# Ordering between the end of weight generation and the pair-multiply loop on the tensor engine

A Trainium2 kernel in raw Bass, reviewed for correctness before it was run.

## The reference

~~~python
import numpy as np
import jax
import jax.numpy as jnp
def _softmax(x, axis=-1):
    return jax.nn.softmax(x, axis=axis)
def _gelu(x):
    return jax.nn.gelu(x, approximate=True)
def _silu(x):
    return jax.nn.silu(x)
def _sigmoid(x):
    return jax.nn.sigmoid(x)
def _layernorm(x, axis=-1, eps=1e-05):
    m = jnp.mean(x, axis=axis, keepdims=True)
    v = jnp.var(x, axis=axis, keepdims=True)
    return (x - m) / jnp.sqrt(v + eps)
def _scatter_add(tgt, idx, src, axis=0):
    return tgt.at[idx].add(src)
def _segment_sum(src, seg, n):
    return jax.ops.segment_sum(src, seg, n)
kernel_name = 'mk_cond_resid_d1_seqx_r4_7cbe75'
def setup_inputs(seed: int=0):
    np.random.seed(seed)
    _w = jnp.asarray
    def _rec_inputs():
        import jax
        import jax.numpy as jnp
        _rk = jax.random.key(seed)
        x = 7.22e-05 + 1 * jax.random.normal(jax.random.fold_in(_rk, 1), (32, 256, 256), jnp.float32)
        _lenS = 256 - jax.random.randint(jax.random.fold_in(_rk, 7), (32,), 0, max(1, 256 // 4) + 1, jnp.int32)
        _lenS2 = 256 - jax.random.randint(jax.random.fold_in(_rk, 8), (32,), 0, max(1, 256 // 4) + 1, jnp.int32)
        cond_8 = jax.random.uniform(jax.random.fold_in(_rk, 11), (32, 8), jnp.float32, 0.0, 0.999837)
        return (x, cond_8)
    x, cond_8 = _rec_inputs()
    def _L0_cond_setup():
        import jax, jax.numpy as jnp
        import numpy as np
        key = jax.random.key(seed)
        k1, k2, k3, k4, k5 = jax.random.split(key, 5)
        B, N, T, O, G = (32, 64, 256, 256, 8)
        x = jax.random.normal(k1, (B, N, T), dtype=jnp.float32)
        y = jax.random.uniform(k2, (B, G), dtype=jnp.float32)
        weight = jax.random.normal(k3, (G, O, T), dtype=jnp.float32) * (1.0 / np.sqrt(T))
        mask = jax.random.uniform(k4, (O, T), dtype=jnp.float32)
        bias = jax.random.normal(k5, (O,), dtype=jnp.float32)
        return {'x': x, 'y': y, 'weight': weight, 'mask': mask, 'bias': bias}
    _L0_cond_all = _L0_cond_setup()
    _L0_cond_in = {k: v for k, v in _L0_cond_all.items() if k in ('weight', 'mask', 'bias')}
    del _L0_cond_all
    return {'x': x, 'cond_8': cond_8, 'L0_cond_weight': _L0_cond_in['weight'], 'L0_cond_mask': _L0_cond_in['mask'], 'L0_cond_bias': _L0_cond_in['bias']}
def reference(x, cond_8, L0_cond_weight, L0_cond_mask, L0_cond_bias):
    import jax
    import jax.numpy as jnp
    def _L0_cond_ref(x, y, weight, mask, bias):
        import jax, jax.numpy as jnp
        import numpy as np
        masked_w = weight * mask[None, :, :]
        w_bot = jnp.einsum('bg,got->bot', y, masked_w)
        return jnp.einsum('bnt,bot->bno', x, w_bot) + bias
    x = x + _L0_cond_ref(x, cond_8, L0_cond_weight, L0_cond_mask, L0_cond_bias)
    return x
_drawn_inputs = setup_inputs
def setup_inputs(seed=0):
    import zlib
    import numpy as np
    out = dict(_drawn_inputs(seed))
    spreads = {}
    factors = {}
    for name, (base, spread) in spreads.items():
        noise = np.random.default_rng([zlib.crc32(name.encode()), seed]).standard_normal(out[name].shape)
        drawn = base * np.exp(spread * noise) if base else spread * noise
        out[name] = jnp.asarray(drawn.astype(out[name].dtype))
    for name, factor in factors.items():
        out[name] = (out[name] * factor).astype(out[name].dtype)
    return out
~~~

## The kernel before

This version read memory that it had not written, or went out of bounds:

~~~text
RuntimeError: Attempt to read data for sbuf tensor w_lo (id: 7) accessed memory that's partially uninitialized
~~~

~~~python
from contextlib import ExitStack
import concourse.bass as bass
from concourse import mybir
P = 128
F32 = mybir.dt.float32
F32R = mybir.dt.float32r
ALU = mybir.AluOpType
ACT = mybir.ActivationFunctionType
AX_X = mybir.AxisListType.X
BANK = 512
XS = 4
CH = 2
def conditional_residual(nc, x, cond, weight, mask, bias, out):
    B, N, T = x.shape
    G, O, _ = weight.shape
    R = P // G
    Q = O // R
    KC = T // P
    J = N // P
    PAIRS = B // 2
    CHUNKS = Q // CH
    GEN = CHUNKS * KC
    PAIR = 2 * J * T
    assert O == N == T and B * R == BANK and CH * BANK == PAIR == KC * BANK and J * O == BANK
    assert PAIRS % XS == 0 and CHUNKS % 2 == 0 and CHUNKS >= 4
    x_dram = x.rearrange("(i b) (p j) t -> i p b (j t)", b=2, j=J)
    out_dram = out.rearrange("(i b) (p j) o -> i p b (j o)", b=2, j=J)
    weight_dram = weight.rearrange("g (r q) t -> (g r) (q t)", q=Q)
    mask_dram = mask.rearrange("(r q) t -> r (q t)", q=Q)
    with ExitStack() as ctx:
        def sb(name, shape, dt=F32):
            return ctx.enter_context(nc.sbuf_tensor(name, shape, dt))
        def psum(name, shape):
            return ctx.enter_context(nc.psum_tensor(name, shape, F32))
        def sem(name):
            return ctx.enter_context(nc.semaphore(name))
        w_hi = sb("w_hi", [P, KC, B, Q, R], F32R)
        w_lo = sb("w_lo", [P, KC, B, Q, R], F32R)
        mw_hi = sb("mw_hi", [P, 2, CH, T], F32R)
        mw_lo = sb("mw_lo", [P, 2, CH, T], F32R)
        y_hi = sb("y_hi", [P, B, R], F32R)
        y_lo = sb("y_lo", [P, B, R], F32R)
        x_ring = sb("x_ring", [P, XS, PAIR])
        out_ring = sb("out_ring", [P, XS, PAIR])
        xt_hi = sb("xt_hi", [P, XS, KC, 2, J, P], F32R)
        xt_lo = sb("xt_lo", [P, XS, KC, 2, J, P], F32R)
        bias_rows = sb("bias_rows", [P, O])
        ident = sb("ident", [P, P])
        cond_rows = sb("cond_rows", [B, G])
        cond_wide = sb("cond_wide", [B, G, R])
        diag = sb("diag", [P, R])
        yt_hi = sb("yt_hi", [P, B], F32R)
        yt_lo = sb("yt_lo", [P, B])
        transposes = psum("transposes", [P, 2, PAIR])
        products = psum("products", [P, 2, PAIR])
        cond_loaded = sem("cond_loaded")
        bias_loaded = sem("bias_loaded")
        ident_zeroed = sem("ident_zeroed")
        ident_ready = sem("ident_ready")
        cond_widened = sem("cond_widened")
        yt_ready = sem("yt_ready")
        yt_hi_ready = sem("yt_hi_ready")
        y_parts_ready = sem("y_parts_ready")
        y_ready = sem("y_ready")
        stage_loaded = [sem(f"stage_loaded{s}") for s in range(XS)]
        masked = sem("masked")
        mw_hi_ready = sem("mw_hi_ready")
        mw_lo_ready = sem("mw_lo_ready")
        x_loaded = [sem(f"x_loaded{s}") for s in range(XS)]
        transposed = sem("transposed")
        xt_hi_ready = sem("xt_hi_ready")
        xt_lo_ready = sem("xt_lo_ready")
        x_biased = sem("x_biased")
        products_ready = sem("products_ready")
        w_hi_ready = sem("w_hi_ready")
        evacuated = sem("evacuated")
        stored = [sem(f"stored{s}") for s in range(XS)]
        block = ctx.enter_context(nc.Block())
        def stage(slot):
            whole = out_ring[:, slot, :].rearrange("p (w f) -> p w f", w=2)
            return whole[:, 0, :], whole[:, 1, :]
        @block.sync
        def _(sp):
            def load_chunk(c):
                raw, masks = stage(c % XS)
                if c >= XS:
                    sp.wait_ge(mw_lo_ready, c - XS + 1)
                cols = slice(c * CH * T, (c + 1) * CH * T)
                sp.dma_start(raw, weight_dram[:, cols]).then_inc(stage_loaded[c % XS], 16)
                for g in range(G):
                    sp.dma_start(masks[g * R:(g + 1) * R, :], mask_dram[:, cols]).then_inc(stage_loaded[c % XS], 16)
            def load_pair(i, slot):
                sp.dma_start(x_ring[:, slot, :].rearrange("p (b f) -> p b f", b=2),
                             x_dram[i]).then_inc(x_loaded[slot], 16)
            sp.dma_start(cond_rows[:], cond).then_inc(cond_loaded, 16)
            load_chunk(0)
            load_chunk(1)
            load_pair(0, 0)
            load_chunk(2)
            load_pair(1, 1)
            sp.dma_start(bias_rows[:], bias.rearrange("(a o) -> a o", a=1).broadcast_to([P, O])).then_inc(bias_loaded, 16)
            load_chunk(3)
            for c in range(XS, CHUNKS):
                load_chunk(c)
            load_pair(2, 2)
            load_pair(3, 3)
            def finish_pair(r, s, more):
                i = r * XS + s
                sp.wait_ge(evacuated, GEN + i + 1)
                sp.dma_start(out_dram[i], out_ring[:, s, :].rearrange("p (b f) -> p b f", b=2)).then_inc(stored[s], 16)
                if more:
                    load_pair(i + XS, s)
            with sp.Fori(0, PAIRS // XS - 1) as r:
                for s in range(XS):
                    finish_pair(r, s, True)
            for s in range(XS):
                finish_pair(PAIRS // XS - 1, s, False)
            for s in range(XS):
                sp.wait_ge(stored[s], 16 * (PAIRS // XS))
        @block.gpsimd
        def _(pool):
            nc.gpsimd.memset(ident[:], 0.0).then_inc(ident_zeroed, 1)
            pool.wait_ge(ident_zeroed, 1)
            nc.gpsimd.affine_select(out=ident[:], in_=ident[:], compare_op=ALU.not_equal, fill=1.0, base=0,
                                    pattern=[[-1, P]], channel_multiplier=1).then_inc(ident_ready, 1)
            def mask_chunk(c):
                raw, masks = stage(c % XS)
                pool.wait_ge(stage_loaded[c % XS], 16 * (1 + G) * (c // XS + 1))
                nc.gpsimd.tensor_tensor(raw, raw, masks, ALU.mult).then_inc(masked, 1)
            def low_chunk(c):
                raw, _ = stage(c % XS)
                pool.wait_ge(mw_hi_ready, c + 1)
                if c >= 2:
                    pool.wait_ge(products_ready, KC * (c - 1))
                nc.gpsimd.tensor_tensor(mw_lo[:, c % 2].rearrange("p q t -> p (q t)"), raw,
                                        mw_hi[:, c % 2].rearrange("p q t -> p (q t)").bitcast(F32),
                                        ALU.subtract).then_inc(mw_lo_ready, 1)
            mask_chunk(0)
            for c in range(CHUNKS):
                if c + 1 < CHUNKS:
                    mask_chunk(c + 1)
                low_chunk(c)
            pool.wait_ge(bias_loaded, 16)
            def add_bias(r, s):
                pool.wait_ge(transposed, r * XS + s + 1)
                rows = x_ring[:, s, :].rearrange("p (a o) -> p a o", o=O)
                nc.gpsimd.tensor_tensor(rows, rows, bias_rows[:].unsqueeze(1).broadcast_to([P, 2 * J, O]),
                                        ALU.add).then_inc(x_biased, 1)
            with pool.Fori(0, PAIRS // XS) as r:
                for s in range(XS):
                    add_bias(r, s)
        @block.tensor
        def _(pe):
            def transpose_pair(i, s, landed):
                pe.wait_ge(x_loaded[s % XS], landed)
                if not isinstance(i, int) or i >= 2:
                    pe.wait_ge(xt_lo_ready, i - 1)
                for k in range(KC):
                    for b in range(2):
                        for j in range(J):
                            src = x_ring[:, s % XS, :].rearrange("p (b j t) -> p b j t", b=2, j=J)
                            dst = transposes[:, s % 2, :].rearrange("p (k b j n) -> p k b j n", k=KC, b=2, j=J)
                            last = nc.tensor.transpose(dst[:, k, b, j, :], src[:, b, j, k * P:(k + 1) * P], ident[:])
                last.then_inc(transposed, 1)
            def weigh_chunk(c):
                pe.wait_ge(mw_hi_ready, c + 1)
                pe.wait_ge(mw_lo_ready, c + 1)
                for k in range(KC):
                    if c >= 1:
                        pe.wait_ge(evacuated, KC * (c - 1) + k + 1)
                    for q in range(CH):
                        high = mw_hi[:, c % 2, q, k * P:(k + 1) * P]
                        low = mw_lo[:, c % 2, q, k * P:(k + 1) * P]
                        dst = products[:, k, q * BANK:(q + 1) * BANK]
                        ym, yl = (y[:].rearrange("p b r -> p (b r)") for y in (y_hi, y_lo))
                        nc.tensor.matmul(dst, high, ym, start=True, stop=False)
                        nc.tensor.matmul(dst, high, yl, start=False, stop=False)
                        last = nc.tensor.matmul(dst, low, ym, start=False, stop=True)
                    last.then_inc(products_ready, 1)
            def multiply_pair(i, s):
                pe.wait_ge(xt_lo_ready, i + 1)
                pe.wait_ge(evacuated, GEN + i - 1 if not isinstance(i, int) or i >= 1 else GEN)
                for b in range(2):
                    for j in range(J):
                        dst = products[:, s % 2, (b * J + j) * O:(b * J + j + 1) * O]
                        for k in range(KC):
                            high, low = xt_hi[:, s, k, b, j, :], xt_lo[:, s, k, b, j, :]
                            wh, wl = (w[:, k, 2 * i + b].rearrange("p q r -> p (q r)") for w in (w_hi, w_lo))
                            nc.tensor.matmul(dst, high, wh, start=(k == 0), stop=False)
                            nc.tensor.matmul(dst, high, wl, start=False, stop=False)
                            last = nc.tensor.matmul(dst, low, wh, start=False, stop=(k == KC - 1))
                last.then_inc(products_ready, 1)
            pe.wait_ge(ident_ready, 1)
            pe.wait_ge(cond_widened, 1)
            nc.tensor.transpose(transposes[:, 1, 0:B], cond_wide[:].rearrange("b g r -> b (g r)"),
                                ident[0:B, 0:B]).then_inc(yt_ready, 1)
            pe.wait_ge(y_ready, 2)
            weigh_chunk(0)
            weigh_chunk(1)
            transpose_pair(0, 0, 16)
            weigh_chunk(2)
            transpose_pair(1, 1, 16)
            for c in range(3, CHUNKS):
                weigh_chunk(c)
            with pe.Fori(0, PAIRS // XS - 1) as r:
                for s in range(XS):
                    i = r * XS + s
                    transpose_pair(i + 2, s + 2, 16 * (r + (s + 2) // XS + 1))
                    multiply_pair(i, s)
            r = PAIRS // XS - 1
            for s in range(XS):
                i = r * XS + s
                if i + 2 < PAIRS:
                    transpose_pair(i + 2, s + 2, 16 * (r + 1))
                multiply_pair(i, s)
        @block.scalar
        def _(act):
            act.wait_ge(yt_ready, 1)
            nc.scalar.copy(yt_hi[:], transposes[:, 1, 0:B]).then_inc(yt_hi_ready, 1)
            def high_chunk(c):
                raw, _ = stage(c % XS)
                act.wait_ge(masked, c + 1)
                if c >= 2:
                    act.wait_ge(products_ready, KC * (c - 1))
                nc.scalar.copy(mw_hi[:, c % 2].rearrange("p q t -> p (q t)"), raw).then_inc(mw_hi_ready, 1)
            def high_weights(c):
                for k in range(KC):
                    act.wait_ge(products_ready, KC * c + k + 1)
                    nc.scalar.copy(w_hi[:, k, :, CH * c:CH * (c + 1), :].rearrange("p b q r -> p q b r"),
                                   products[:, k, :].rearrange("p (q b r) -> p q b r", q=CH, r=R)
                                   ).then_inc(w_hi_ready, 1)
            def high_pair(i, s):
                act.wait_ge(transposed, i + 1)
                if not isinstance(i, int) or i >= XS:
                    act.wait_ge(products_ready, GEN + i - XS + 1)
                nc.scalar.copy(xt_hi[:, s % XS].rearrange("p k b j n -> p (k b j n)"),
                               transposes[:, s % 2, :]).then_inc(xt_hi_ready, 1)
            high_chunk(0)
            high_chunk(1)
            for c in range(CHUNKS):
                high_weights(c)
                if c + 2 < CHUNKS:
                    high_chunk(c + 2)
                if c in (1, 2):
                    high_pair(c - 1, c - 1)
            with act.Fori(0, PAIRS // XS - 1) as r:
                for s in range(XS):
                    high_pair(r * XS + s + 2, s + 2)
            r = PAIRS // XS - 1
            for s in range(XS - 2):
                high_pair(r * XS + s + 2, s + 2)
        @block.vector
        def _(dve):
            dve.wait_ge(cond_loaded, 16)
            nc.vector.tensor_copy(cond_wide[:], cond_rows[:].unsqueeze(2).broadcast_to([B, G, R])).then_inc(cond_widened, 1)
            dve.wait_ge(ident_ready, 1)
            nc.vector.tensor_reduce(diag[:], ident[:].rearrange("p (g r) -> p r g", r=R), axis=AX_X,
                                    op=ALU.add).then_inc(y_parts_ready, 1)
            dve.wait_ge(yt_hi_ready, 1)
            nc.vector.tensor_tensor(yt_lo[:], transposes[:, 1, 0:B], yt_hi[:].bitcast(F32),
                                    ALU.subtract).then_inc(y_parts_ready, 1)
            dve.wait_ge(y_parts_ready, 2)
            for y, yt in ((y_hi, yt_hi[:].bitcast(F32)), (y_lo, yt_lo[:])):
                nc.vector.tensor_tensor(y[:], yt.unsqueeze(2).broadcast_to([P, B, R]),
                                        diag[:].unsqueeze(1).broadcast_to([P, B, R]), ALU.mult).then_inc(y_ready, 1)
            def low_weights(c):
                for k in range(KC):
                    dve.wait_ge(w_hi_ready, KC * c + k + 1)
                    high, low = (w[:, k, :, CH * c:CH * (c + 1), :].rearrange("p b q r -> p q b r") for w in (w_hi, w_lo))
                    nc.vector.tensor_tensor(low, products[:, k, :].rearrange("p (q b r) -> p q b r", q=CH, r=R),
                                            high.bitcast(F32), ALU.subtract).then_inc(evacuated, 1)
            def low_pair(i, s):
                dve.wait_ge(xt_hi_ready, i + 1)
                high, low = (xt[:, s % XS].rearrange("p k b j n -> p (k b j n)") for xt in (xt_hi, xt_lo))
                nc.vector.tensor_tensor(low, transposes[:, s % 2, :], high.bitcast(F32),
                                        ALU.subtract).then_inc(xt_lo_ready, 1)
            def finish_pair(r, s):
                i = r * XS + s
                dve.wait_ge(products_ready, GEN + i + 1)
                dve.wait_ge(x_biased, i + 1)
                dve.wait_ge(stored[s], 16 * r)
                split = {"a": 2 * J, "r": R}
                nc.vector.tensor_tensor(
                    out_ring[:, s, :].rearrange("p (a r q) -> p a r q", **split),
                    products[:, s % 2, :].rearrange("p (a q r) -> p a r q", **split),
                    x_ring[:, s, :].rearrange("p (a r q) -> p a r q", **split), ALU.add).then_inc(evacuated, 1)
            for c in range(CHUNKS):
                low_weights(c)
                if c in (1, 2):
                    low_pair(c - 1, c - 1)
            with dve.Fori(0, PAIRS // XS - 1) as r:
                for s in range(XS):
                    low_pair(r * XS + s + 2, s + 2)
                    finish_pair(r, s)
            r = PAIRS // XS - 1
            for s in range(XS):
                if s + 2 < XS:
                    low_pair(r * XS + s + 2, s + 2)
                finish_pair(r, s)
_INS = ["x", "cond_8", "L0_cond_weight", "L0_cond_mask", "L0_cond_bias"]
def kernel(**inputs):
    import numpy as np
    import concourse.bacc as bacc
    from concourse.bass_utils import run_bass_kernel_spmd
    nc = bacc.Bacc("TRN2", target_bir_lowering=False, num_devices=1)
    arrays, args = {}, []
    for name in _INS:
        a = np.ascontiguousarray(inputs[name])
        arrays[f"in_{name}"] = a
        args.append(nc.dram_tensor(f"in_{name}", a.shape, mybir.dt.from_np(a.dtype), kind="ExternalInput").ap())
    shape = inputs["x"].shape
    out = nc.dram_tensor("out", shape, F32, kind="ExternalOutput").ap()
    conditional_residual(nc, *args, out)
    result = run_bass_kernel_spmd(nc, [arrays], core_ids=[0])
    return result.results[0]["out"]
~~~

## The change

The kernel builds per-batch conditional weights on chip as high and low float32r parts. It then streams sixteen batch pairs through transpose, split, three-term matmul and a residual add. This change makes the tensor engine wait for all `GEN` weight evacuations once, before it enters the pair loop. The wait inside `multiply_pair` is then left to cover only the reuse of the two `products` slots, with one formula for every trip.

~~~diff
--- before.py
+++ after.py
@@ -178,9 +178,9 @@
                         last = nc.tensor.matmul(dst, low, ym, start=False, stop=True)
                     last.then_inc(products_ready, 1)
             def multiply_pair(i, s):
                 pe.wait_ge(xt_lo_ready, i + 1)
-                pe.wait_ge(evacuated, GEN + i - 1 if not isinstance(i, int) or i >= 1 else GEN)
+                pe.wait_ge(evacuated, GEN + i - 1)
                 for b in range(2):
                     for j in range(J):
                         dst = products[:, s % 2, (b * J + j) * O:(b * J + j + 1) * O]
                         for k in range(KC):
@@ -201,8 +201,9 @@
             weigh_chunk(2)
             transpose_pair(1, 1, 16)
             for c in range(3, CHUNKS):
                 weigh_chunk(c)
+            pe.wait_ge(evacuated, GEN)
             with pe.Fori(0, PAIRS // XS - 1) as r:
                 for s in range(XS):
                     i = r * XS + s
                     transpose_pair(i + 2, s + 2, 16 * (r + (s + 2) // XS + 1))
~~~

## The check

The check is the build for the chip, then a run in the instruction-level simulator with its race detector on. The run must end, and the outputs must be finite and agree with the reference within bounds. The ways it can end:

A. it passes
B. a data race: two accesses to the same memory (SBUF, PSUM or DRAM) that nothing orders, a PSUM bank conflict among them
C. a semaphore race: a wait that different increments can meet, or an increment or clear that is not ordered with a wait and can change what the wait sees
D. deadlock or hang: instructions wait on each other for ever, whether the build finds the cycle, the simulator stops, or the run times out
E. NaN or inf turns up in an output or on the way
F. wrong values: finite, but they differ from the reference by more than the check allows
G. a read of memory that was never written or still holds another tile's data, or an access out of bounds
H. the build refuses the kernel: no space, an operand or instruction that the hardware rules do not allow, or a check of the builder such as low-precision accumulation
I. the chip stops the program with an error

## The review, before the run

Sizes: R=16, Q=16, KC=2, J=2, PAIRS=16, CHUNKS=8, GEN=16, PAIR=1024.

**Earlier fault.** In the `Fori`, `i` is a register expression, so the old conditional never took its `else GEN` branch. Pair 0 waited for `evacuated >= 15`. The sixteenth evacuation (chunk 7, k=1) writes `w_lo[:, 1, :, 14:16, :]`, which pair 0 reads. That matches "partially uninitialized".

**New wait.** `pe.wait_ge(evacuated, GEN)` stands after all eight `weigh_chunk` calls and before the loop.
- The sixteen DVE increments cover every (k, q) block of `w_lo`.
- DVE waited on `w_hi_ready` before each one, so ACT's writes of `w_hi` are ordered too.
- It cannot deadlock. `low_weights(7)` needs `w_hi_ready` 16, which needs `products_ready` 16, and PE has already issued that. ACT and DVE also need pairs 0 and 1 transposed, and those come earlier in PE order.

**`products` slots.**
- Pair 0 uses slot 0, last read by evacuation 15. Pair 1 uses slot 1, last read by evacuation 16 = GEN+1-1.
- Pair i≥2 needs the finish of pair i-2, count GEN+i-1, which is the value waited for. The integer tail (i=12..15) uses the same formula.
- DVE reads one two-bank slot while PE writes the other, so no bank collides.

**`transposes` slots.** PE waits for `xt_lo_ready >= i-1`, so pair i-2 has been read by ACT and then DVE. The early `yt` use of slot 1 is closed by `y_ready` 2.

**`xt_hi`/`xt_lo` ring.** ACT waits for `products_ready >= GEN+i-3`, which is the multiply of pair i-4. For i=2 and 3 this gives 15 and 16, already met, and both slots are fresh. DVE's write of `xt_lo` follows through `xt_hi_ready`.

**`x_ring`.** The chain is load, PE transpose, pool bias add (`transposed`), DVE add (`x_biased`), then SP reload after `evacuated >= GEN+i+1`. PE's load counts are 16(r+1) for slots 2 and 3, and 16(r+2) for slots 0 and 1, matching pair i+2.

**`out_ring`.** It doubles as weight staging. The first DVE output write waits for `products_ready` 17, after PE consumed `mw_lo_ready` 8, so all staging readers are done. Later writes wait for `stored[s] >= 16*r`.

**Loop progress.** PE runs T2, M0, T3, M1, T4, M2. T4 needs x slot 0 reloaded, hence finish 0, which needs M0, the bias add and low pair 2 (after T2). All precede T4 in PE order. The general case T(i+2) needs finish i-2, hence M(i-2) and T(i), both earlier.

**Trip counts.** High and low pairs: 2 + 12 + 2 = 16. Multiplies: 12 + 4. Bias adds: 4×4. Stores: four per slot, and SP ends on 64.

**Semaphores.** Each compute semaphore has one incrementing engine. A later DMA round on `x_loaded`, `stored` or `stage_loaded` is issued only after a consumer has seen the whole previous round, so no partial DMA count can meet a wait.

**PSUM accumulation.** Two 256-column groups share a bank but run one after the other. The Trainium skill's PSUM page says a starting matmul clears the bank's written-bits, not its data, so the finished group keeps its result.

**Layout.** o = r·Q+q throughout. `w` columns are (q r), the finish reads `"p (a q r) -> p a r q"`, and x is viewed as (r q). Rows n = p·J+j agree between load, transpose and store. `diag` selects r = p mod 16, so y gives cond[b,g] at the matching r.

**Numerics.** Both products keep hi·hi, hi·lo and lo·hi; only lo·lo is dropped.

**Build.** Operands and allocations are unchanged from a version that built and ran as far as the first multiply.

**Least trusted place.** The steady-state loop past the first multiply, with its strided final add and register-valued waits, since the earlier run stopped before it. The counts above close it.

Chances: A 90%, B 3%, C 1%, D 1%, E 0.5%, F 2.5%, G 1%, H 0.5%, I 0.5%.

Forecast: A

## The result

The version passed the check.

## Why

**What the two edits do.** Only one of them changes behaviour. `multiply_pair` receives an integer `i` only in the tail, where `r = PAIRS // XS - 1 = 3` and `i` runs 12 to 15. There the old conditional already gave `GEN + i - 1`. Inside `pe.Fori`, `i` is built from the loop variable. If that is not a Python int, the conditional gave the same formula and the `else GEN` branch was never reached. The effective difference between the failing and passing runs is then `pe.wait_ge(evacuated, GEN)`.

**The end of weight generation.** `GEN` is 8 chunks times 2 = 16. In the earlier version pair 0 waited for `GEN + 0 - 1 = 15`. The sixteenth `evacuated` increment follows chunk 7, k=1, which writes the last two `q` columns of the k=1 half of `w_lo`, for every batch. Pair 0 reads that half as `wl`. The earlier run stopped with `sbuf tensor w_lo (id: 7) accessed memory that's partially uninitialized`, which fits. Now PE holds until all sixteen writes are done. `w_hi` is covered as well, because DVE does `dve.wait_ge(w_hi_ready, KC * c + k + 1)` before each increment.

**Where the wait stands.** It follows `weigh_chunk(7)`. Evacuations 15 and 16 need that chunk's products, so the same wait placed before it would leave PE waiting on work it had not issued (not run).

**`products` reuse.** Pair 0 takes slot 0, last read by evacuation 15. Pair 1 takes slot 1, last read by evacuation 16. From pair 2 on, `GEN + i - 1` is the count after the finish of pair i-2, the slot's last reader. A value of `GEN + i + 1` would wait for the pair's own finish and never end. `GEN + i` would complete but would make each multiply wait for the previous pair's finish (neither was run).

**Rings in the loop.** `xt_hi` is rewritten only after `act.wait_ge(products_ready, GEN + i - XS + 1)`, the multiply of pair i-4. `x_ring` is reloaded only after `sp.wait_ge(evacuated, GEN + i + 1)`. DVE reached that count after `x_biased`, which pool raises after `transposed`. From the second trip on, `out_ring` is rewritten after `dve.wait_ge(stored[s], 16 * r)`; on the first trip that wait is for 0, and the wait for `products_ready` at `GEN + i + 1` is what puts the write after the weight-staging readers. In each case the waited count is reached after the last user of the slot.

**Numbers.** The split keeps three products of four and drops low times low. The columns of `w` are `(q r)`, and the final add reads products as `"p (a q r) -> p a r q"` against x as `"p (a r q)"`, so both mean o = r·16 + q.

**What is not settled.** No run has the wait alone or the simplified formula alone; that the latter is neutral is read from the code. The earlier error text names the tensor but not the engine or trip, so the link to pair 0 is an inference from the counts. Margins by which the other waits hold are not measured.

## On a chip

The pass does not show how float32r products round on the chip, or how the real engine timing falls; no chip run is shown. The code puts semaphore waits between the engines that share each PSUM slot, which is what the Trainium skill's page "PSUM — Partial Sum Buffer" asks for, since an overlap there raises an error on hardware.

## The review in hindsight

The forecast was right. The deciding step was to turn the old wait into a number: "Pair 0 waited for `evacuated >= 15`", then to name the missing sixteenth write as `w_lo[:, 1, :, 14:16, :]` and match it to the tool message. The second necessary step was to ask whether the new wait could block. The review placed it after all eight `weigh_chunk` calls and traced `low_weights(7)` back to `products_ready` 16, already issued.

It then went on past the first multiply, where on that reading the earlier run stopped, and checked slot reuse for `products`, `transposes`, `xt_hi`/`xt_lo`, `x_ring` and `out_ring`, and the trip counts. It did not go through the two-slot reuse of `mw_hi` and `mw_lo`. That mattered, because a repaired first fault says nothing about the code behind it.

One small gap is that it gave both halves of the argument, the `else GEN` branch never taken and the integer tail from 12 to 15 on the same formula, without drawing the conclusion that the simplified formula changes nothing. That would have reduced the change to a single added wait.

## What to carry to other kernels

When one counted semaphore serves both a setup phase and a steady loop, check the first trip separately: a wait that is exact for slot reuse can be one short for data the setup phase produced. A Python `isinstance(i, int)` test inside a hardware loop is decided once, when the code is traced, so it cannot single out trip 0 at run time; a wait before the loop is one way to cover that trip. Check that such a wait stands after the last of the waiting engine's own instructions that the awaited count depends on, and then check the rest of the loop, which a run that stopped early has not exercised.
